# A change to a kernel

A Trainium2 kernel in Tile for eight cores. Each change is traced through the code before it is run; then its result is given, and at the end why.

## The inputs

From the reference program:

~~~python
kernel_name = 'mk_prb_d1_jaxref_r8_53a8ca'
_drawn_inputs = setup_float32
def setup_float32(seed: int=0):
    np.random.seed(seed)
    _w = jnp.asarray
    def _L0_attn_setup():
        import math
        import jax, jax.numpy as jnp
        import numpy as np
        B, T, C, H = (1, 512, 128, 16)
        HD = C // H
        def get_slopes(n):
            def pow2(n):
                start = 2 ** (-2 ** (-(math.log2(n) - 3)))
                return [start * start ** i for i in range(n)]
            if math.log2(n).is_integer():
                return pow2(n)
            cp2 = 2 ** math.floor(math.log2(n))
            return pow2(cp2) + get_slopes(2 * cp2)[0::2][:n - cp2]
        key = jax.random.key(0)
        ks = jax.random.split(key, 5)
        x = jax.random.normal(ks[0], (B, T, C), dtype=jnp.float32)
        mk = lambda k: 0.02 * jax.random.normal(k, (C, C), dtype=jnp.float32)
        return {'x': x, 'Wq': mk(ks[1]), 'bq': jnp.zeros((C,), jnp.float32), 'Wk': mk(ks[2]), 'bk': jnp.zeros((C,), jnp.float32), 'Wv': mk(ks[3]), 'bv': jnp.zeros((C,), jnp.float32), 'Wo': 0.02 / math.sqrt(24) * jax.random.normal(ks[4], (C, C), dtype=jnp.float32), 'bo': jnp.zeros((C,), jnp.float32)}
    _L0_attn_in = _L0_attn_setup()
    def _L0_ffn_setup():
        import jax, jax.numpy as jnp
        import numpy as np
        D_MODEL = 128
        HIDDEN = 512
        NUM_EXPERTS = 8
        TOP_K = 2
        DEPTH = 12
        DEPTH_SCALE = 1.0 / np.sqrt(DEPTH)
        key = jax.random.key(0)
        k_x, k_r, k_g, k_u, k_d = jax.random.split(key, 5)
        s_in = 1.0 / np.sqrt(D_MODEL)
        s_hid = 1.0 / np.sqrt(HIDDEN)
        return {'x': jax.random.normal(k_x, (2, 256, D_MODEL), dtype=jnp.float32), 'Wr': jax.random.normal(k_r, (D_MODEL, NUM_EXPERTS), dtype=jnp.float32) * s_in, 'Wg': jax.random.normal(k_g, (NUM_EXPERTS, D_MODEL, HIDDEN), dtype=jnp.float32) * s_in, 'Wu': jax.random.normal(k_u, (NUM_EXPERTS, D_MODEL, HIDDEN), dtype=jnp.float32) * s_in, 'Wd': jax.random.normal(k_d, (NUM_EXPERTS, HIDDEN, D_MODEL), dtype=jnp.float32) * s_hid}
    _L0_ffn_in = _L0_ffn_setup()
    _d = {'L0_attn_x': _L0_attn_in['x'], 'L0_attn_Wq': _L0_attn_in['Wq'], 'L0_attn_bq': _L0_attn_in['bq'], 'L0_attn_Wk': _L0_attn_in['Wk'], 'L0_attn_bk': _L0_attn_in['bk'], 'L0_attn_Wv': _L0_attn_in['Wv'], 'L0_attn_bv': _L0_attn_in['bv'], 'L0_attn_Wo': _L0_attn_in['Wo'], 'L0_attn_bo': _L0_attn_in['bo'], 'L0_ffn_Wr': _L0_ffn_in['Wr'], 'L0_ffn_Wg': _L0_ffn_in['Wg'], 'L0_ffn_Wu': _L0_ffn_in['Wu'], 'L0_ffn_Wd': _L0_ffn_in['Wd']}
    _x0 = _d['L0_attn_x']
    _d['L0_attn_x'] = jax.random.normal(jax.random.fold_in(jax.random.key(0), 1), (4, 1024, 128), dtype=_x0.dtype)
    del _x0
    return _d
def setup_float32(seed=0):
    import zlib
    import numpy as np
    out = dict(_drawn_inputs(seed))
    spreads = {'L0_attn_bq': (0.0, 0.8),
     'L0_attn_bk': (0.0, 0.8),
     'L0_attn_bv': (0.0, 0.8),
     'L0_attn_bo': (0.0, 0.1)}
    factors = {'L0_attn_Wq': 8.0, 'L0_attn_Wk': 8.0, 'L0_attn_Wv': 8.0, 'L0_attn_Wo': 8.0}
    for name, (base, spread) in spreads.items():
        noise = np.random.default_rng([zlib.crc32(name.encode()), seed]).standard_normal(out[name].shape)
        drawn = base * np.exp(spread * noise) if base else spread * noise
        out[name] = jnp.asarray(drawn.astype(out[name].dtype))
    for name, factor in factors.items():
        out[name] = (out[name] * factor).astype(out[name].dtype)
    return out
def setup_inputs():
    return {k: jnp.asarray(v).astype(jnp.bfloat16) for k, v in setup_float32(0).items()}
~~~

## The kernel

This version passes the check below. Parts that the changes do not touch are left out, as marked.

~~~python
import math
import ml_dtypes
import numpy as np
import concourse.bass as bass
from concourse import mybir
BF = mybir.dt.bfloat16
F32 = mybir.dt.float32
U32 = mybir.dt.uint32
AF = mybir.ActivationFunctionType
ALU = mybir.AluOpType
AX = mybir.AxisListType
NH = 16
HD = 8
SC = 1.0 / math.sqrt(8.0)
CAP = 192
HC = CAP // 2
NBF = ml_dtypes.bfloat16
LMIN = 1e-25
LMAX = 1e30
BIG = 3e38
def input_shard_spec():
    return {"L0_attn_x": (("core_a", "core_b"), None, None)}
def _f32cols(a):
    a = np.ascontiguousarray(a.astype(np.float32))
    return a.view(np.uint16).view(NBF)
def _consts():
    slopes = np.array([2.0 ** (-0.5 * (i + 1)) for i in range(NH)], np.float64) * math.sqrt(8.0)
    s_hi = slopes.astype(NBF)
    s_mid = (slopes - s_hi.astype(np.float64)).astype(NBF)
    cc = np.zeros((4, 1024 + 512), NBF)
    k = np.arange(1024)
    q = 2 * np.arange(512)
    for o, v in ((0, k), (1024, q)):
        cc[0, o : o + len(v)] = 1.0
        cc[1, o : o + len(v)] = (v // 8) * 8 - 1024
        cc[2, o : o + len(v)] = v % 8 + 1
        cc[3, o : o + len(v)] = 1.0
    lw = np.zeros((3, 2, 2, 8, 16), NBF)
    for h in range(8):
        for g in range(2):
            a, b = s_hi[8 * g + h], s_mid[8 * g + h]
            lw[0, 1, g, h, 8:10] = 1.0
            lw[1, 1, g, h, 10:12] = 1.0
            lw[2, 1, g, h, 12:15] = 1.0
            lw[2, 0, g, h, 8:12] = np.array([a, b, a, b])
            lw[0:2, 0, g, h, 12] = -a
    hx = np.zeros((128, 8, 128), NBF)
    for h in range(8):
        hx[16 * h : 16 * h + 16, h] = 1.0
    st = np.zeros((128, CAP + 256), NBF)
    st[:, 0:CAP] = np.arange(CAP)[None, :]
    o = CAP
    st[:, o : o + 128] = (np.arange(128)[:, None] < np.arange(128)[None, :]).astype(np.float32)
    st[:, o + 128 : o + 256] = 1.0
    s2 = np.zeros((128, 8 + 8 + 32), np.float32)
    s2[:, 0:8] = np.arange(8)[None, :]
    s2[:, 8:16] = np.arange(8)[None, :] * CAP
    dyn = np.zeros((2, 128, 64 + 4), NBF)
    for hb in range(2):
        p = np.arange(128)[:, None]
        c = np.arange(64)[None, :]
        dyn[hb, :, 0:64] = np.where(p <= 2 * c + hb, 0.0, -1e30)
        dyn[hb, :, 64:68] = _f32cols(np.tile(np.array([[1.0 - hb, float(hb)]]), (128, 1)))
    fm = np.zeros((2, 128, 1792 + 960), NBF)
    p = np.arange(128)[:, None]
    for hb in range(2):
        fm[hb, :, 0:1792] = np.where(np.arange(1792)[None, :] - 768 <= 2 * p + hb, 0.0, -1e38)
        fm[hb, :, 1792:] = np.where(p <= 2 * (np.arange(960)[None, :] - 448) + hb, 0.0, -1e38)
    return cc, lw, hx, np.eye(128).astype(NBF), st, s2, dyn, fm
def kernel(tc, ins, outs):
    nc = tc.nc
    x = ins["L0_attn_x"]
    out = outs[0]
    cc_np, lw_np, hx_np, id_np, st_np, s2_np, dyn_np, fm_np = _consts()
    lw_d = nc.inline_tensor(lw_np, name="lw_const")
    hx_d = nc.inline_tensor(hx_np, name="hx_const")
    id_d = nc.inline_tensor(id_np, name="id_const")
    cc_d = nc.inline_tensor(cc_np, name="cc_const")
    st_d = nc.inline_tensor(st_np, name="st_const")
    s2_d = nc.inline_tensor(s2_np, name="s2_const")
    dyn_d = nc.inline_tensor(dyn_np, name="dyn_const")
    fm_d = nc.inline_tensor(fm_np, name="fm_const")
    ydr = tc.dram_tile([8 * CAP, 128], BF, name="ydr")
    with (
        tc.sbuf_pool(name="cst", bufs=1) as cst,
        tc.sbuf_pool(name="wk", bufs=4) as wk,
        tc.psum_pool(name="ps", bufs=1) as ps,
    ):
        nc.scalar.preload_act_table_set("exp_and_others")
        x_sb = cst.tile([128, 2, 4, 128], BF, name="x_sb")
        xv = x[0].rearrange("(a p i) c -> p a i c", a=2, i=4)
        nc.sync.dma_start(out=x_sb[:, 0], in_=xv[:, 0])
        warm = cst.tile([128, 512], BF, name="warm")
        wk_p = cst.tile([128, 2, 8, 16], BF, name="wk_p")
        wq_p = cst.tile([128, 2, 2, 8, 16], BF, name="wq_p")
        lw = cst.tile([4, 2, 2, 8, 16], BF, name="lw")
        epsb = cst.tile([128, 1], F32, name="epsb")
        va = [cst.tile([128, 4, 16, 10], BF, name=f"va{a}") for a in range(2)]
        ph = [cst.tile([128, 16, 128], BF, name=f"ph{k}") for k in range(2)]
        nc.vector.memset(warm[:], 0.0)
        nc.vector.memset(lw[0:1], 0.0)
        nc.vector.memset(epsb[:], -0.5)
        nc.vector.memset(wk_p[:], 0.0)
        nc.vector.memset(wq_p[:], 0.0)
        for a in range(2):
            nc.gpsimd.memset(va[a][:, :, :, 8:9], 1.0)
        for k in range(2):
            nc.vector.memset(ph[k][:, :, 0:64], 0.0)
        wps = ps.tile([128, 512], F32, name="wps", tag="gu", bufs=4)
        def keep_warm(k):
            for _ in range(k):
                nc.tensor.matmul(wps[:], warm[:, 0:128], warm[:], start=True, stop=True)
        wqkv = cst.tile([128, 3, 128], BF, name="wqkv")
        cc = cst.tile([4, cc_np.shape[1]], BF, name="cc")
        ident_t = cst.tile([128, 128], BF, name="ident_t")
        ident = ident_t[:]
        hx = cst.tile([128, 8, 128], BF, name="hx")
        nc.scalar.dma_start(out=wqkv[:, 1, :], in_=ins["L0_attn_Wk"][:, :])
        nc.gpsimd.dma_start(out=ident, in_=id_d[:, :])
        nc.sync.dma_start(out=wqkv[:, 0, :], in_=ins["L0_attn_Wq"][:, :])
        nc.scalar.dma_start(out=x_sb[:, 1], in_=xv[:, 1])
        nc.sync.dma_start(out=cc[:], in_=cc_d[:, :])
        nc.sync.dma_start(out=lw[1:4], in_=lw_d[:, :, :, :, :])
        for n, k in enumerate(("bq", "bk")):
            nc.scalar.dma_start(out=lw[0:1, n, :, :, 0:8], in_=ins["L0_attn_" + k][:].rearrange("(o g h d) -> o g h d", o=1, g=2, h=8), allow_slow_non_contiguous=True)
        nc.sync.dma_start(out=hx[:], in_=hx_d[:, :, :])
        nc.sync.dma_start(out=wqkv[:, 2, :], in_=ins["L0_attn_Wv"][:, :])
        pid = nc.gpsimd.partition_id()
        dyn = cst.tile([128, 68], BF, name="dyn")
        nc.gpsimd.dma_start(out=dyn[:], in_=dyn_d[bass.ds(pid % 2, 1), :, :].rearrange("o p f -> p (o f)"))
        cmask = dyn[:, 0:64]
        sel = dyn[:, 64:68].bitcast(F32)
        st = cst.tile([128, st_np.shape[1]], BF, name="st")
        nc.sync.dma_start(out=st[:], in_=st_d[:, :])
        iota = st[:, 0:CAP]
        tri = st[:, CAP : 128 + CAP]
        ones = st[:, 128 + CAP : 256 + CAP]
        one_row = st[0:1, 128 + CAP : 129 + CAP]
        wr = cst.tile([128, 8], BF, name="wr")
        nc.sync.dma_start(out=wr[:], in_=ins["L0_ffn_Wr"][:, :])
        s2 = cst.tile([128, s2_np.shape[1]], F32, name="s2")
        nc.sync.dma_start(out=s2[:], in_=s2_d[:, :])
        iota8 = s2[:, 0:8]
        ecap = s2[:, 8:16]
        wg = cst.tile([128, 8, 512], BF, name="wg")
        wu = cst.tile([128, 8, 512], BF, name="wu")
        wd = cst.tile([128, 8, 4, 128], BF, name="wd")
        bvr = cst.tile([1, 128], BF, name="bvr")
        nc.sync.dma_start(out=bvr[:], in_=ins["L0_attn_bv"][:].rearrange("(o c) -> o c", o=1))
        xq_res = cst.tile([128, 4, 128], BF, name="xq_res")
        x2 = x[0].rearrange("(t p two) c -> two p t c", two=2, p=128)
        wo = cst.tile([128, 128], BF, name="wo")
        bo = cst.tile([128, 128], BF, name="bo")
        gv = ins["L0_ffn_Wg"][:, :, :].rearrange("e p f -> p e f")
        uv = ins["L0_ffn_Wu"][:, :, :].rearrange("e p f -> p e f")
        dv = ins["L0_ffn_Wd"][:, :, :].rearrange("e (k p) c -> p e k c", p=128)
        for e in range(0, 8, 2):
            nc.sync.dma_start(out=wg[:, e : e + 2, :], in_=gv[:, e : e + 2, :])
            nc.sync.dma_start(out=wu[:, e : e + 2, :], in_=uv[:, e : e + 2, :])
            if e == 0:
                nc.sync.dma_start(out=wo[:], in_=ins["L0_attn_Wo"][:, :])
            for ee in (e, e + 1):
                nc.sync.dma_start(out=wd[:, ee], in_=dv[:, ee])
            if e == 0:
                nc.sync.dma_start(out=bo[:], in_=ins["L0_attn_bo"][:].rearrange("(o c) -> o c", o=1).broadcast_to([128, 128]))
        nc.gpsimd.tensor_copy(wk_p[:, :, :, 0:8], wqkv[:, 1, :].rearrange("p (g h d) -> p g h d", g=2, h=8))
        wr2 = cst.tile([128, 2, 8], BF, name="wr2")
        id2 = cst.tile([128, 2, 128], BF, name="id2")
        nc.gpsimd.dma_start(out=xq_res[:], in_=x2[bass.ds(pid % 2, 1)].rearrange("o p t c -> (o p) t c"))
        stats = cst.tile([128, 8, 6], F32, name="stats")
        mv = [cst.tile([128, 4, 2], F32, name=f"mv{a}") for a in range(2)]
        rstd = [cst.tile([128, 4], F32, name=f"rstd{a}") for a in range(2)]
        lnv = [cst.tile([128, 4], F32, name=f"lnv{a}") for a in range(2)]
        xn = cst.tile([128, 8, 128], BF, name="xn")
        xT = [cst.tile([128, 512], BF, name=f"xT{a}") for a in range(2)]
        kT = [cst.tile([128, 2, 512], BF, name=f"kT{a}") for a in range(2)]
        qs = [cst.tile([128, 2, 256], BF, name=f"qs{a}") for a in range(2)]
        qpad = [[cst.tile([128, 8, 128], BF, name=f"qpad{g}_{t}") for t in range(4)] for g in range(2)]
        kps, qps, xps, vps = {}, {}, {}, {}
        def consts(a):
            tg = dict(tag="s", bufs=3) if a == 0 else dict(tag="gu", bufs=4)
            kps[a] = [ps.tile([128, 512], F32, name="kp", **tg) for _ in range(2)]
            qps[a] = ps.tile([128, 2, 256], F32, name="qp", tag="gu", bufs=4)
            for g in range(2):
                nc.tensor.matmul(kps[a][g][:], lw[:, 1, g].rearrange("o h d -> o (h d)"), cc[:, 512 * a : 512 * a + 512], start=True, stop=False, skip_group_check=True)
            for g in range(2):
                nc.tensor.matmul(qps[a][:, g, :], lw[:, 0, g].rearrange("o h d -> o (h d)"), cc[:, 1024 + 256 * a : 1280 + 256 * a], start=(g == 0), stop=False, skip_group_check=True)
        def bn(a, lo, hi):
            for i in range(lo, hi):
                nc.vector.bn_stats(stats[:, 4 * a + i, :], x_sb[:, a, i, :])
        def aggr(a):
            for i in range(4):
                nc.vector.bn_aggr(mv[a][:, i, :], stats[:, 4 * a + i, :])
        def rs(a):
            nc.gpsimd.tensor_scalar_add(lnv[a][:], mv[a][:, :, 1], 1e-5)
            nc.gpsimd.tensor_tensor(rstd[a][:], lnv[a][:], epsb[:].broadcast_to([128, 4]), ALU.pow)
        def scale_x(a, eng):
            for i in range(4):
                eng.tensor_scalar(xn[:, 4 * a + i, :], x_sb[:, a, i, :], mv[a][:, i, 0:1], rstd[a][:, i : i + 1], ALU.subtract, ALU.mult)
        def flip(a):
            xps[a] = ps.tile([128, 4, 128], BF, name="xT_ps", tag="o" if a == 0 else "gu", bufs=1 if a == 0 else 4)
            for i in range(4):
                nc.tensor.transpose(xps[a][:, i, :], xn[:, 4 * a + i, :], ident)
        def flip2(a, cp):
            cp(xT[a][:].rearrange("c (p i) -> c i p", i=4), xps[a][:])
        def proj_k(a):
            for g in range(2):
                nc.tensor.matmul(kps[a][g][:], wk_p[:, g].rearrange("p h d -> p (h d)"), xT[a][:], start=False, stop=True, skip_group_check=True)
        def proj_q(a):
            ev = xT[a][:].rearrange("p (j two) -> p two j", two=2)
            for g in range(2):
                for par in range(2):
                    nc.tensor.matmul(qps[a][:, g, :], wq_p[:, par, g].rearrange("p h d -> p (h d)"), ev[:, par, :], start=False, stop=(par == 1), skip_group_check=True)
        def proj_v(a):
            vps[a] = ps.tile([128, 4, 128], F32, name="vp", tag="gu", bufs=4)
            for i in range(4):
                nc.tensor.matmul(vps[a][:, i, :], xT[a][:, 128 * i : 128 * i + 128], wqkv[:, 2, :], start=True, stop=True)
        def evac_k(a, g, cp):
            cp(kT[a][:, g, :], kps[a][g][:])
        def evac_q(a):
            nc.vector.tensor_copy(qs[a][:], qps[a][:])
        def evac_v(a):
            nc.scalar.copy(va[a][:, :, :, 0:8], vps[a][:].rearrange("p i (h d) -> p i h d", d=8))
        def pad(eng, g, t):
            q = qs[t // 2][:, g, 128 * (t % 2) : 128 * (t % 2) + 128]
            eng.tensor_tensor(qpad[g][t][:], q.rearrange("p (o q) -> p o q", o=1).broadcast_to([128, 8, 128]), hx[:], ALU.mult)
        bvc = cst.tile([128, 1], F32, name="bvc")
        resid = cst.tile([128, 4, 128], F32, name="resid")
        lg = cst.tile([128, 4, 8], F32, name="lg")
        mx = cst.tile([128, 4, 8], F32, name="mx")
        ix = cst.tile([128, 4, 8], U32, name="ix")
        ixf = cst.tile([128, 4, 2], F32, name="ixf")
        oh = cst.tile([128, 4, 2, 8], F32, name="oh")
        sm = cst.tile([128, 4, 8], BF, name="sm")
        base = cst.tile([128, 4, 8], F32, name="base")
        posm = cst.tile([128, 4, 8], F32, name="posm")
        slot = cst.tile([128, 4, 2], F32, name="slot")
        sidx = cst.tile([128, 4, 2], U32, name="sidx")
        ww = cst.tile([128, 4, 2], F32, name="ww")
        mo = [None] * 4
        xn_own = cst.tile([128, 4, 128], BF, name="xn_own")
        pm = cst.tile([128, 8, 4, CAP], BF, name="pm")
        xg = cst.tile([128, 8, CAP], BF, name="xg")
        yg = cst.tile([128, 4, 2, 128], BF, name="yg")
        ydv = ydr[:].rearrange("(e j p) c -> e p j c", j=2, p=HC)
        def route1():
            lg_ps = ps.tile([128, 4, 8], F32, name="lg_ps", tag="gu", bufs=4)
            xo_ps = ps.tile([128, 4, 128], F32, name="xo_ps", tag="gu", bufs=4)
            for t in range(4):
                ev = xT[t // 2][:, 256 * (t % 2) : 256 * (t % 2) + 256].rearrange("p (j two) -> p two j", two=2)
                for par in range(2):
                    nc.tensor.matmul(lg_ps[:, t, :], ev[:, par, :], wr2[:, par, :], start=(par == 0), stop=(par == 1))
            for t in range(4):
                ev = xT[t // 2][:, 256 * (t % 2) : 256 * (t % 2) + 256].rearrange("p (j two) -> p two j", two=2)
                for par in range(2):
                    nc.tensor.matmul(xo_ps[:, t, :], ev[:, par, :], id2[:, par, :], start=(par == 0), stop=(par == 1))
            nc.vector.tensor_copy(lg[:], lg_ps[:])
            for t in range(4):
# ... lines 259 to 264 left out
            nc.vector.tensor_tensor(oh[:], i8b, ixb, ALU.is_equal)
            nc.vector.tensor_tensor(sm[:], oh[:, :, 0, :], oh[:, :, 1, :], ALU.add)
            nc.vector.tensor_copy(xn_own[:], xo_ps[:])
        def route2():
            cum = ps.tile([128, 4, 8], F32, name="cum", tag="gu", bufs=4)
            for t in range(4):
                nc.tensor.matmul(cum[:, t, :], tri, sm[:, t, :], start=True, stop=(t == 0))
                for t2 in range(t):
                    nc.tensor.matmul(cum[:, t, :], ones, sm[:, t2, :], start=False, stop=(t2 == t - 1))
            nc.vector.scalar_tensor_tensor(posm[:], sm[:], -1024.0, cum[:], ALU.mult, ALU.add)
            nc.vector.tensor_scalar_add(posm[:], posm[:], 1024.0)
            ecb = ecap.rearrange("p (a e) -> p a e", a=1).broadcast_to([128, 4, 8])
            nc.vector.tensor_tensor(base[:], cum[:], ecb, ALU.add)
        dl = cst.tile([128, 4], F32, name="dl")
        ex = cst.tile([128, 4], F32, name="ex")
        dn = cst.tile([128, 4], F32, name="dn")
        def route4():
            nc.vector.tensor_tensor(dl[:], mx[:, :, 1], mx[:, :, 0], ALU.subtract)
        def route5():
            nc.scalar.activation(ex[:], dl[:], AF.Exp)
# ... lines 285 to 295 left out
        ]
        def build(e, t):
            (nc.vector if e < 4 else nc.gpsimd).tensor_scalar(pm[:, e, t, :], iota, posm[:, t, e : e + 1], None, ALU.is_equal)
        gps, yps = {}, {}
        def gather(e):
            gp = ps.tile([128, 2, CAP], F32, name="gp", tag="gu", bufs=4)
            for ee in range(2):
                for t in range(4):
                    nc.tensor.matmul(gp[:, ee, :], xn_own[:, t, :], pm[:, e + ee, t, :], start=(t == 0), stop=(t == 3))
            gps[e] = gp
        def gather2(e):
            nc.vector.tensor_copy(xg[:, e : e + 2, :], gps.pop(e)[:])
        hs, gus, sgs = {}, {}, {}
        def chunk_mm(e, m):
            gu = ps.tile([128, 2, CAP], F32, name="gu", tag="gu", bufs=4)
            nc.tensor.matmul(gu[:, 0, :], wg[:, e, 128 * m : 128 * m + 128], xg[:, e, :], start=True, stop=True)
            nc.tensor.matmul(gu[:, 1, :], wu[:, e, 128 * m : 128 * m + 128], xg[:, e, :], start=True, stop=True)
            gus[(e, m)] = gu
        def chunk_act(e, m):
            gu = gus.pop((e, m))
            th = wk.tile([128, CAP], BF, name="th", tag="th", bufs=4)
            nc.scalar.activation(th[:], gu[:, 0, :], AF.Tanh, scale=0.5)
            sg = wk.tile([128, CAP], BF, name="sg", tag="sg", bufs=4)
            nc.vector.scalar_tensor_tensor(sg[:], th[:], 1.0, gu[:, 0, :], ALU.add, ALU.mult)
            sgs[(e, m)] = (sg, gu)
        def chunk_mul(e, m):
            sg, gu = sgs.pop((e, m))
            hh = wk.tile([128, CAP], BF, name="hh", tag="hh", bufs=10)
            nc.vector.tensor_tensor(hh[:], sg[:], gu[:, 1, :], ALU.mult)
            hs[(e, m)] = hh
        def down(e):
            yp = ps.tile([HC, 2, 128], F32, name="yp", tag="gu", bufs=4)
            for j in range(2):
                for m in range(4):
                    nc.tensor.matmul(yp[:, j, :], hs[(e, m)][:, HC * j : HC * j + HC], wd[:, e, m, :], start=(m == 0), stop=(m == 3))
            yps[e] = yp
        def down2(e):
            yp = yps.pop(e)
            ys = wk.tile([HC, 2, 128], BF, name="ys", tag="ys", bufs=3)
            nc.scalar.copy(ys[:], yp[:])
            nc.sync.dma_start(out=ydv[e], in_=ys[:])
        order = [1, 0, 3, 2]
        last_t = order[-1]
        def fetch():
            for t in order:
                for k in range(2):
                    nc.gpsimd.indirect_dma_start(out=yg[:, t, k, :], out_offset=None, in_=ydr[:, :], in_offset=bass.IndirectOffsetOnAxis(ap=sidx[:, t, k : k + 1], axis=0))
        fs = {}
        evs = [cst.tile([128, 8, 128], BF, name=f"every{t}") for t in range(4)]
        fins = [cst.tile([128, 128], BF, name=f"fin{t}") for t in range(4)]
        ov = out.rearrange("b (t p two) c -> t p b (two c)", two=2, p=128)
        def send(t):
            with tc.collective(replica_groups=[list(range(8))], shared_outs=[evs[t][:]], sems=1) as c:
                (recv,) = c.sems
                c.remote_dma_broadcast_einops(evs[t][:], fins[t][:], remote_sem=recv, repeat="R p f -> S p R f")
                c.wait_inc(recv, 16, acquire=[evs[t][:]])
            nc.sync.dma_start(out=ov[t], in_=evs[t][:].rearrange("p (b two) c -> p b (two c)", two=2))
# ... lines 353 to 360 left out
        def emit_s(n):
            t, first, last, kind, i, g, hh = ul[n]
            s = ps.tile([128, 512], F32, name="s", tag="s", bufs=3)
            st_s[n] = s
            kt = kT[i // 4][:, g, 128 * (i % 4) : 128 * (i % 4) + 128]
            if kind == "h":
                nc.tensor.matmul(s[:], kt, qpad[g][t][:, :, 64:128], start=True, stop=False)
                nc.tensor.matmul(s[:], ident, cm.broadcast_to([128, 8, 64]), start=False, stop=True)
            else:
                if kind == "d":
                    nc.tensor.matmul(s[:].rearrange("p (h q) -> p h q", h=4)[:, :, 0:64], ident, cm.broadcast_to([128, 4, 64]), start=True, stop=False, skip_group_check=True)
                nc.tensor.matmul(s[:], kt, qpad[g][t][:, 4 * hh : 4 * hh + 4, :], start=(kind == "f"), stop=True, skip_group_check=True)
        def emit_exp(n):
            t, first, last, kind, i, g, hh = ul[n]
            s = st_s.pop(n)
            if kind == "h":
                p = ph[(t + g) % 2] if False else ph[t % 2][:, 8 * g : 8 * g + 8, :]
                nc.scalar.activation(p[:, :, 64:128], s[:].rearrange("p (h q) -> p h q", h=8), AF.Exp, scale=SC)
            else:
                p = wk.tile([128, 4, 128], BF, name="p", tag="p", bufs=8)
                nc.scalar.activation(p[:], s[:].rearrange("p (h q) -> p h q", h=4), AF.Exp, scale=SC)
            st_p[n] = p
        def emit_pv(n):
            t, first, last, kind, i, g, hh = ul[n]
            if first:
                st_o[t] = ps.tile([128, 16, 9], F32, name="o", tag="o")
            o = st_o[t]
            p = st_p.pop(n)
            for h in range(8 if kind == "h" else 4):
                hd = 8 * g + h if kind == "h" else 8 * g + 4 * hh + h
                nc.tensor.matmul(o[:, hd, :], p[:, h, :], va[i // 4][:, i % 4, hd, 0:9], start=(first and h == 0), stop=True, skip_group_check=True)
        fin_q = []
        good = cst.tile([128, 96], BF, name="good")
        good_l = cst.tile([128, 16], BF, name="good_l")
        def check_route():
            nc.vector.scalar_tensor_tensor(good[:, 64:96], posm[:].rearrange("p t e -> p (t e)"), CAP - 0.5, sm[:].rearrange("p t e -> p (t e)"), ALU.is_lt, ALU.is_equal)
        def check_sums(t, o):
            l = o[:, :, 8:9].rearrange("p h o -> p (h o)")
            nc.vector.tensor_scalar(good_l[:], l, LMIN, None, ALU.is_ge)
            nc.vector.scalar_tensor_tensor(good[:, 16 * t : 16 * t + 16], l, LMAX, good_l[:], ALU.is_le, ALU.mult)
        def poison():
            gs_ps = ps.tile([128, 96], F32, name="gs_ps", tag="gu", bufs=4)
            nc.tensor.matmul(gs_ps[:], ones, good[:], start=True, stop=True)
            gmin = cst.tile([128, 1], F32, name="gmin")
            nc.vector.tensor_reduce(gmin[:], gs_ps[:], AX.X, ALU.min)
            nc.vector.tensor_scalar(pz[:], gmin[:], 127.5, BIG, ALU.is_lt, ALU.mult)
        pz = cst.tile([128, 1], F32, name="pz")
        def finish(t):
            o = st_o.pop(t)
            rec = wk.tile([128, 16, 1], F32, name="rec", tag="rec", bufs=2)
            nc.vector.reciprocal(rec[:], o[:, :, 8:9])
            on = wk.tile([128, 16, 8], BF, name="on", tag="on", bufs=2)
# ... lines 413 to 415 left out
            def f1():
                oT_ps = ps.tile([128, 128], BF, name="oT_ps", tag="gu", bufs=4)
                nc.tensor.transpose(oT_ps[:], on[:].rearrange("p h d -> p (h d)"), ident)
                oT = wk.tile([128, 128], BF, name="oT", tag="oT", bufs=2)
                nc.vector.tensor_scalar_add(oT[:], oT_ps[:], bvc[:])
                box["oT"] = oT
            def f2():
                f_ps = ps.tile([128, 128], F32, name="f_ps", tag="gu", bufs=4)
                nc.tensor.matmul(f_ps[:], box["oT"][:], wo[:], start=True, stop=True)
                if t != last_t:
                    fs[t] = cst.tile([128, 128], F32, name=f"fs{t}")
                    nc.vector.tensor_tensor(fs[t][:], f_ps[:], resid[:, t, :], ALU.add)
                else:
                    fs[t] = f_ps
            fin_q.extend([f1, f2])
            return f1, f2
        def combine(t):
            a = cst.tile([128, 128], F32, name=f"mo{t}")
            base_t = fs[t][:] if t != last_t else resid[:, t, :]
            nc.vector.scalar_tensor_tensor(a[:], yg[:, t, 0, :], ww[:, t, 0:1], base_t, ALU.mult, ALU.add)
            if t != last_t:
                nc.vector.scalar_tensor_tensor(fins[t][:], yg[:, t, 1, :], ww[:, t, 1:2], a[:], ALU.mult, ALU.add)
                send(t)
            else:
                nc.vector.scalar_tensor_tensor(a[:], yg[:, t, 1, :], ww[:, t, 1:2], a[:], ALU.mult, ALU.add)
                mo[t] = a
        n_units = len(ul)
        FIRST = 14
        slot_of = []
        for c in range(32):
            slot_of.append(FIRST + c)
        by_slot = {}
        def at(n, f):
            by_slot.setdefault(n, []).append(f)
# ... lines 450 to 457 left out
        for pr in range(1, 4):
            lo, hi = slot_of[8 * (pr - 1)], slot_of[8 * pr] - 6
            items = [(2 * pr + ee, t) for ee in range(2) for t in range(4)]
            if pr >= 2:
                lo, hi = 9, 10
            for q, it in enumerate(items):
                at(lo + q * (hi - lo) // 8, lambda it=it: build(*it))
            at(slot_of[8 * pr] - 5, lambda pr=pr: gather(2 * pr))
            at(slot_of[8 * pr] - 4, lambda pr=pr: gather2(2 * pr))
        combs = order[:-1]
        for q, t in enumerate(combs):
            at(min(n_units - 1, m_end + 18 + 3 * q), lambda t=t: combine(t))
        def misc_pe():
            bvc_ps = ps.tile([128, 1], F32, name="bvc_ps", tag="gu", bufs=4)
            nc.tensor.matmul(bvc_ps[:], bvr[:], one_row, start=True, stop=True)
            nc.vector.tensor_copy(bvc[:], bvc_ps[:])
        at(1, lambda: [nc.gpsimd.tensor_tensor(resid[:, t, :], xq_res[:, t, :], bo[:], ALU.add) for t in range(4)])
        for t in range(0):
            nc.gpsimd.tensor_tensor(resid[:, t, :], xq_res[:, t, :], bo[:], ALU.add)
        act, dve = nc.scalar.copy, nc.vector.tensor_copy
        at(0, lambda: flip(1))
        at(1, lambda: flip2(1, dve))
        at(2, route1)
        at(3, lambda: consts(1))
        at(4, lambda: proj_q(1))
        at(4, route2)
        at(5, lambda: evac_q(1))
        at(5, lambda: proj_k(1))
        for ee in range(2):
            for t in range(4):
                at(6 + (4 * ee + t) // 2, lambda ee=ee, t=t: build(ee, t))
        at(6, lambda: evac_k(1, 0, act))
        at(7, lambda: evac_k(1, 1, act))
        at(8, lambda: proj_v(1))
        at(9, lambda: evac_v(1))
        at(9, route4)
        at(10, lambda: gather(0))
        at(11, lambda: gather2(0))
        for g in range(2):
            at(12 + 2 * g, lambda g=g: pad(nc.vector, g, 3))
            at(13, lambda g=g: pad(nc.gpsimd, g, 2))
        at(13, route5)
        at(16, misc_pe)
        for q, f in enumerate(late):
            at(30 + 2 * q, f)
        E = mybir.EngineType
        with tc.manual_schedule(engines={E.PE, E.Activation, E.DVE}):
            pvn = 0
            keep_warm(7)
            bn(0, 0, 4)
            aggr(0)
            rs(0)
            consts(0)
            keep_warm(1)
            scale_x(0, nc.vector)
            flip(0)
            flip2(0, act)
            for par in range(2):
                nc.vector.tensor_scalar_mul(wq_p[:, par, :, :, 0:8], wqkv[:, 0, :].rearrange("p (g h d) -> p g h d", g=2, h=8), sel[:, par : par + 1])
            bn(1, 0, 4)
            aggr(1)
            rs(1)
            scale_x(1, nc.gpsimd)
            proj_q(0)
            evac_q(0)
            proj_k(0)
            evac_k(0, 0, act)
            pad(nc.vector, 0, 1)
            evac_k(0, 1, act)
            pad(nc.vector, 1, 1)
            for g in range(2):
                pad(nc.gpsimd, g, 0)
            proj_v(0)
            evac_v(0)
            for par in range(2):
                nc.gpsimd.tensor_scalar_mul(wr2[:, par, :], wr[:], sel[:, par : par + 1])
                nc.gpsimd.tensor_scalar_mul(id2[:, par, :], ident, sel[:, par : par + 1])
            emit_s(0)
            emit_s(1)
            for n in range(n_units):
# ... lines 538 to 564 left out
            while fin_q:
                fin_q.pop(0)()
            nc.vector.scalar_tensor_tensor(fins[last_t][:], fs[last_t][:], pz[:], mo[last_t][:], ALU.add, ALU.add)
        send(last_t)
        seen = cst.tile([1, 8], F32, name="seen")
        nseen = cst.tile([1, 1], F32, name="nseen")
        redo = cst.tile([1, 1], U32, name="redo")
# ... lines 572 to 575 left out
        with tc.If(again != 0, preferred_fallthrough_block=False):
            with tc.sbuf_pool(name="fb", bufs=1) as fb:
                fm = fb.tile([128, 1792 + 960], BF, name="fm")
                nc.gpsimd.dma_start(out=fm[:], in_=fm_d[bass.ds(pid % 2, 1), :, :].rearrange("o p f -> p (o f)"))
                qf = fb.tile([128, 2, 32, 128], BF, name="qf")
                kf = fb.tile([128, 2, 1024], BF, name="kf")
                vf = fb.tile([128, 8, 16, 9], BF, name="vf")
# ... lines 583 to 585 left out
                for a in range(2):
                    nc.vector.tensor_copy(kf[:, :, 512 * a : 512 * a + 512], kT[a][:])
                    nc.vector.tensor_copy(vf[:, 4 * a : 4 * a + 4, :, :], va[a][:, :, :, 0:9])
                rm = fb.tile([128, 2, 32], F32, name="rm")
                with tc.For_i(0, 32) as i:
                    for g in range(2):
                        sb = fb.tile([128, 1024], F32, name="sb", tag="sb", bufs=2)
                        for a in range(2):
                            s = ps.tile([128, 512], F32, name="s", tag="s", bufs=3)
                            nc.tensor.matmul(s[:], qf[:, g, bass.ds(i, 1), :].rearrange("p o q -> p (o q)"), kf[:, g, 512 * a : 512 * a + 512], start=True, stop=True)
                            nc.vector.tensor_tensor(sb[:, 512 * a : 512 * a + 512], s[:], fm[:, bass.ds((3 - i // 8) * 256 + 512 * a, 512)], ALU.add)
                        nc.vector.tensor_reduce(rm[:, g, bass.ds(i, 1)], sb[:], AX.X, ALU.max)
                for g in range(2):
                    for t in range(4):
                        rmt = rm[:, g, 8 * t : 8 * t + 8]
                        mm = fb.tile([128, 8, 16], BF, name="mm", tag="mm", bufs=2)
# ... lines 602 to 604 left out
                        m_ps = ps.tile([128, 128], BF, name="m_ps", tag="gu", bufs=4)
                        nc.tensor.transpose(m_ps[:], mm[:].rearrange("p h d -> p (h d)"), ident)
                        mt = fb.tile([128, 128], BF, name="mt", tag="mt", bufs=2)
                        nc.vector.tensor_copy(mt[:], m_ps[:])
                        mh = fb.tile([128, 8, 128], BF, name="mh", tag="mh", bufs=2)
                        nc.vector.tensor_tensor(mh[:], mt[:].rearrange("p (o q) -> p o q", o=1).broadcast_to([128, 8, 128]), hx[:], ALU.mult)
                        qft = qf[:, g, 8 * t : 8 * t + 8, :]
                        nc.vector.tensor_tensor(qft, qft, mh[:], ALU.add)
                xqf = fb.tile([128, 512], BF, name="xqf")
                for a in range(2):
# ... lines 615 to 618 left out
                oh2 = fb.tile([128, 4, 2, 8], F32, name="oh2")
                cb = fb.tile([128, 4, 8], F32, name="cb")
                acc = fb.tile([128, 4, 128], F32, name="acc")
# ... lines 622 to 626 left out
                with tc.For_i(0, 8) as e:
                    hd = []
                    for m in range(4):
                        gps2 = ps.tile([128, 512], F32, name="g2", tag="gu", bufs=4)
                        ups2 = ps.tile([128, 512], F32, name="u2", tag="gu", bufs=4)
                        nc.tensor.matmul(gps2[:], wg[:, bass.ds(e, 1), 128 * m : 128 * m + 128].rearrange("p o f -> p (o f)"), xqf[:], start=True, stop=True)
                        nc.tensor.matmul(ups2[:], wu[:, bass.ds(e, 1), 128 * m : 128 * m + 128].rearrange("p o f -> p (o f)"), xqf[:], start=True, stop=True)
                        th = fb.tile([128, 512], BF, name="th2", tag="th2", bufs=2)
                        nc.scalar.activation(th[:], gps2[:], AF.Tanh, scale=0.5)
                        nc.vector.scalar_tensor_tensor(th[:], th[:], 1.0, gps2[:], ALU.add, ALU.mult)
                        hh = fb.tile([128, 512], BF, name="hh2", tag="hh2", bufs=5)
                        nc.vector.tensor_tensor(hh[:], th[:], ups2[:], ALU.mult)
                        hd.append(hh)
                    y2 = ps.tile([128, 4, 128], F32, name="y2", tag="gu", bufs=4)
# ... lines 641 to 645 left out
                fo = fb.tile([128, 4, 128], BF, name="fo")
                oa = fb.tile([128, 4, 16, 9], F32, name="oa")
                nc.vector.memset(oa[:], 0.0)
                with tc.For_i(0, 32) as n:
                    o2 = ps.tile([128, 16, 9], F32, name="o2", tag="o")
                    for g in range(2):
                        for hh in range(2):
                            s = ps.tile([128, 512], F32, name="s", tag="s", bufs=3)
# ... lines 654 to 656 left out
                            p2 = fb.tile([128, 4, 128], BF, name="p2", tag="p2", bufs=2)
# ... lines 658 to 663 left out
                for t in range(4):
                    rec = fb.tile([128, 16, 1], F32, name="rec2", tag="rec2", bufs=2)
                    nc.vector.reciprocal(rec[:], oa[:, t, :, 8:9])
                    on = fb.tile([128, 16, 8], BF, name="on2", tag="on2", bufs=2)
                    nc.vector.tensor_tensor(on[:], oa[:, t, :, 0:8], rec[:].broadcast_to([128, 16, 8]), ALU.mult)
                    oT_ps = ps.tile([128, 128], BF, name="oT_ps2", tag="gu", bufs=4)
                    nc.tensor.transpose(oT_ps[:], on[:].rearrange("p h d -> p (h d)"), ident)
                    oT = fb.tile([128, 128], BF, name="oT2", tag="oT2", bufs=2)
                    nc.vector.tensor_scalar_add(oT[:], oT_ps[:], bvc[:])
                    f_ps = ps.tile([128, 128], F32, name="f_ps2", tag="gu", bufs=4)
                    nc.tensor.matmul(f_ps[:], oT[:], wo[:], start=True, stop=True)
                    nc.vector.tensor_tensor(fo[:, t, :], f_ps[:], acc[:, t, :], ALU.add)
                ef = fb.tile([128, 8, 512], BF, name="ef")
# ... lines 677 to 680 left out
                for t in range(4):
                    ev = fb.tile([128, 8, 128], BF, name=f"ef{t}")
# ... lines 683 to 685 left out
~~~

## The check

Each version is built for the chip and then run in the instruction-level simulator with its race detector on. The run must end, and the outputs must be finite and agree with the reference within bounds. A version can fail by a data race, a semaphore race, a deadlock, NaN or inf, wrong values, a read of memory that it has not written, or a refusal by the build. The simulator fills memory that was never written with NaN and refuses most reads of bytes that still belong to an earlier tile. Tile gives a tile its slot at its first write; tiles of one tag take their slots in the order in which the code first writes them, while other ready work may be reordered; a deadlock over slots is found when the kernel is built. The race detector takes semaphore waits and drains, with what follows from them, as order. Queue order serves between TensorE's matmuls and transposes, except in the row-tile case below; on another engine it does not order a compute instruction's write after an earlier compute instruction's read, whatever the distance. It also counts as data races, when nothing orders them, two engines on one PSUM bank and 32-partition quadrant, reads included; two matmuls from different row tiles of one tiling mode into one bank and quadrant; and two Pool instructions in which different Q7 cores both read or both write the same 16 partitions, the cores being counted from each operand's start partition. A wait on an engine's compute instruction covers its earlier compute instructions. Most reads of SBUF or PSUM bytes last written under another tensor's name are refused, padding included.

## Change 1, to the kernel above

~~~diff
--- before.py
+++ after.py
@@ -44,6 +44,7 @@
             lw[2, 1, g, h, 12:15] = 1.0
             lw[2, 0, g, h, 8:12] = np.array([a, b, a, b])
             lw[0:2, 0, g, h, 12] = -a
+    lc = np.concatenate([lw.reshape(3, 512), cc[1:4]], axis=1)
     hx = np.zeros((128, 8, 128), NBF)
     for h in range(8):
         hx[16 * h : 16 * h + 16, h] = 1.0
@@ -66,16 +67,15 @@
     for hb in range(2):
         fm[hb, :, 0:1792] = np.where(np.arange(1792)[None, :] - 768 <= 2 * p + hb, 0.0, -1e38)
         fm[hb, :, 1792:] = np.where(p <= 2 * (np.arange(960)[None, :] - 448) + hb, 0.0, -1e38)
-    return cc, lw, hx, np.eye(128).astype(NBF), st, s2, dyn, fm
+    return lc, hx, np.eye(128).astype(NBF), st, s2, dyn, fm
 def kernel(tc, ins, outs):
     nc = tc.nc
     x = ins["L0_attn_x"]
     out = outs[0]
-    cc_np, lw_np, hx_np, id_np, st_np, s2_np, dyn_np, fm_np = _consts()
-    lw_d = nc.inline_tensor(lw_np, name="lw_const")
+    lc_np, hx_np, id_np, st_np, s2_np, dyn_np, fm_np = _consts()
+    lc_d = nc.inline_tensor(lc_np, name="lc_const")
     hx_d = nc.inline_tensor(hx_np, name="hx_const")
     id_d = nc.inline_tensor(id_np, name="id_const")
-    cc_d = nc.inline_tensor(cc_np, name="cc_const")
     st_d = nc.inline_tensor(st_np, name="st_const")
     s2_d = nc.inline_tensor(s2_np, name="s2_const")
     dyn_d = nc.inline_tensor(dyn_np, name="dyn_const")
@@ -86,24 +86,27 @@
         tc.sbuf_pool(name="wk", bufs=4) as wk,
         tc.psum_pool(name="ps", bufs=1) as ps,
     ):
-        nc.scalar.preload_act_table_set("exp_and_others")
+        nc.scalar.preload_act_table_set("natural_log_exp_and_others")
         x_sb = cst.tile([128, 2, 4, 128], BF, name="x_sb")
         xv = x[0].rearrange("(a p i) c -> p a i c", a=2, i=4)
         nc.sync.dma_start(out=x_sb[:, 0], in_=xv[:, 0])
         warm = cst.tile([128, 512], BF, name="warm")
         wk_p = cst.tile([128, 2, 8, 16], BF, name="wk_p")
         wq_p = cst.tile([128, 2, 2, 8, 16], BF, name="wq_p")
-        lw = cst.tile([4, 2, 2, 8, 16], BF, name="lw")
+        lc = cst.tile([4, 512 + 1536], BF, name="lc")
+        lw = lc[:, 0:512].rearrange("o (n g h d) -> o n g h d", n=2, g=2, h=8)
+        cc = lc[:, 512:2048]
         epsb = cst.tile([128, 1], F32, name="epsb")
         va = [cst.tile([128, 4, 16, 10], BF, name=f"va{a}") for a in range(2)]
         ph = [cst.tile([128, 16, 128], BF, name=f"ph{k}") for k in range(2)]
         nc.vector.memset(warm[:], 0.0)
-        nc.vector.memset(lw[0:1], 0.0)
+        nc.vector.memset(lc[0:1, 0:512], 0.0)
+        nc.vector.memset(lc[0:1, 512:2048], 1.0)
         nc.vector.memset(epsb[:], -0.5)
+        eps5 = cst.tile([128, 1], F32, name="eps5")
+        nc.vector.memset(eps5[:], 1e-5)
         nc.vector.memset(wk_p[:], 0.0)
         nc.vector.memset(wq_p[:], 0.0)
-        for a in range(2):
-            nc.gpsimd.memset(va[a][:, :, :, 8:9], 1.0)
         for k in range(2):
             nc.vector.memset(ph[k][:, :, 0:64], 0.0)
         wps = ps.tile([128, 512], F32, name="wps", tag="gu", bufs=4)
@@ -111,23 +114,23 @@
             for _ in range(k):
                 nc.tensor.matmul(wps[:], warm[:, 0:128], warm[:], start=True, stop=True)
         wqkv = cst.tile([128, 3, 128], BF, name="wqkv")
-        cc = cst.tile([4, cc_np.shape[1]], BF, name="cc")
         ident_t = cst.tile([128, 128], BF, name="ident_t")
         ident = ident_t[:]
         hx = cst.tile([128, 8, 128], BF, name="hx")
-        nc.scalar.dma_start(out=wqkv[:, 1, :], in_=ins["L0_attn_Wk"][:, :])
-        nc.gpsimd.dma_start(out=ident, in_=id_d[:, :])
-        nc.sync.dma_start(out=wqkv[:, 0, :], in_=ins["L0_attn_Wq"][:, :])
-        nc.scalar.dma_start(out=x_sb[:, 1], in_=xv[:, 1])
-        nc.sync.dma_start(out=cc[:], in_=cc_d[:, :])
-        nc.sync.dma_start(out=lw[1:4], in_=lw_d[:, :, :, :, :])
         for n, k in enumerate(("bq", "bk")):
             nc.scalar.dma_start(out=lw[0:1, n, :, :, 0:8], in_=ins["L0_attn_" + k][:].rearrange("(o g h d) -> o g h d", o=1, g=2, h=8), allow_slow_non_contiguous=True)
-        nc.sync.dma_start(out=hx[:], in_=hx_d[:, :, :])
-        nc.sync.dma_start(out=wqkv[:, 2, :], in_=ins["L0_attn_Wv"][:, :])
+        nc.sync.dma_start(out=lc[1:4], in_=lc_d[:, :])
+        nc.gpsimd.dma_start(out=wqkv[:, 1, :], in_=ins["L0_attn_Wk"][:, :])
         pid = nc.gpsimd.partition_id()
         dyn = cst.tile([128, 68], BF, name="dyn")
         nc.gpsimd.dma_start(out=dyn[:], in_=dyn_d[bass.ds(pid % 2, 1), :, :].rearrange("o p f -> p (o f)"))
+        nc.sync.dma_start(out=ident, in_=id_d[:, :])
+        nc.scalar.dma_start(out=x_sb[:, 1], in_=xv[:, 1])
+        nc.sync.dma_start(out=wqkv[:, 0, :], in_=ins["L0_attn_Wq"][:, :])
+        nc.sync.dma_start(out=hx[:], in_=hx_d[:, :, :])
+        nc.sync.dma_start(out=wqkv[:, 2, :], in_=ins["L0_attn_Wv"][:, :])
+        for a in range(2):
+            nc.gpsimd.memset(va[a][:, :, :, 8:9], 1.0)
         cmask = dyn[:, 0:64]
         sel = dyn[:, 64:68].bitcast(F32)
         st = cst.tile([128, st_np.shape[1]], BF, name="st")
@@ -163,10 +166,8 @@
                 nc.sync.dma_start(out=wd[:, ee], in_=dv[:, ee])
             if e == 0:
                 nc.sync.dma_start(out=bo[:], in_=ins["L0_attn_bo"][:].rearrange("(o c) -> o c", o=1).broadcast_to([128, 128]))
-        nc.gpsimd.tensor_copy(wk_p[:, :, :, 0:8], wqkv[:, 1, :].rearrange("p (g h d) -> p g h d", g=2, h=8))
         wr2 = cst.tile([128, 2, 8], BF, name="wr2")
         id2 = cst.tile([128, 2, 128], BF, name="id2")
-        nc.gpsimd.dma_start(out=xq_res[:], in_=x2[bass.ds(pid % 2, 1)].rearrange("o p t c -> (o p) t c"))
         stats = cst.tile([128, 8, 6], F32, name="stats")
         mv = [cst.tile([128, 4, 2], F32, name=f"mv{a}") for a in range(2)]
         rstd = [cst.tile([128, 4], F32, name=f"rstd{a}") for a in range(2)]
@@ -191,6 +192,9 @@
         def aggr(a):
             for i in range(4):
                 nc.vector.bn_aggr(mv[a][:, i, :], stats[:, 4 * a + i, :])
+        def rs0():
+            nc.scalar.activation(lnv[0][:], mv[0][:, :, 1], AF.Ln, bias=eps5[:])
+            nc.scalar.activation(rstd[0][:], lnv[0][:], AF.Exp, scale=-0.5)
         def rs(a):
             nc.gpsimd.tensor_scalar_add(lnv[a][:], mv[a][:, :, 1], 1e-5)
             nc.gpsimd.tensor_tensor(rstd[a][:], lnv[a][:], epsb[:].broadcast_to([128, 4]), ALU.pow)
@@ -440,7 +444,7 @@
                 nc.vector.scalar_tensor_tensor(a[:], yg[:, t, 1, :], ww[:, t, 1:2], a[:], ALU.mult, ALU.add)
                 mo[t] = a
         n_units = len(ul)
-        FIRST = 14
+        FIRST = 16
         slot_of = []
         for c in range(32):
             slot_of.append(FIRST + c)
@@ -459,7 +463,7 @@
             lo, hi = slot_of[8 * (pr - 1)], slot_of[8 * pr] - 6
             items = [(2 * pr + ee, t) for ee in range(2) for t in range(4)]
             if pr >= 2:
-                lo, hi = 9, 10
+                lo, hi = 12, 13
             for q, it in enumerate(items):
                 at(lo + q * (hi - lo) // 8, lambda it=it: build(*it))
             at(slot_of[8 * pr] - 5, lambda pr=pr: gather(2 * pr))
@@ -471,44 +475,46 @@
             bvc_ps = ps.tile([128, 1], F32, name="bvc_ps", tag="gu", bufs=4)
             nc.tensor.matmul(bvc_ps[:], bvr[:], one_row, start=True, stop=True)
             nc.vector.tensor_copy(bvc[:], bvc_ps[:])
-        at(1, lambda: [nc.gpsimd.tensor_tensor(resid[:, t, :], xq_res[:, t, :], bo[:], ALU.add) for t in range(4)])
+        at(12, lambda: [nc.gpsimd.tensor_tensor(resid[:, t, :], xq_res[:, t, :], bo[:], ALU.add) for t in range(4)])
         for t in range(0):
             nc.gpsimd.tensor_tensor(resid[:, t, :], xq_res[:, t, :], bo[:], ALU.add)
         act, dve = nc.scalar.copy, nc.vector.tensor_copy
-        at(0, lambda: flip(1))
-        at(1, lambda: flip2(1, dve))
-        at(2, route1)
-        at(3, lambda: consts(1))
-        at(4, lambda: proj_q(1))
-        at(4, route2)
-        at(5, lambda: evac_q(1))
-        at(5, lambda: proj_k(1))
+        at(0, lambda: scale_x(1, nc.vector))
+        at(1, lambda: flip(1))
+        at(2, lambda: flip2(1, dve))
+        at(4, route1)
+        at(5, lambda: consts(1))
+        at(6, lambda: proj_q(1))
+        at(8, route2)
+        at(8, lambda: proj_k(1))
         for ee in range(2):
             for t in range(4):
-                at(6 + (4 * ee + t) // 2, lambda ee=ee, t=t: build(ee, t))
-        at(6, lambda: evac_k(1, 0, act))
-        at(7, lambda: evac_k(1, 1, act))
-        at(8, lambda: proj_v(1))
-        at(9, lambda: evac_v(1))
-        at(9, route4)
-        at(10, lambda: gather(0))
-        at(11, lambda: gather2(0))
+                at(9 + (4 * ee + t) // 3, lambda ee=ee, t=t: build(ee, t))
+        at(9, lambda: evac_k(1, 0, act))
+        at(10, lambda: evac_k(1, 1, act))
+        at(11, lambda: proj_v(1))
+        at(11, lambda: evac_q(1))
+        at(12, lambda: evac_v(1))
+        at(12, route4)
+        at(13, lambda: gather(0))
+        at(14, lambda: gather2(0))
         for g in range(2):
-            at(12 + 2 * g, lambda g=g: pad(nc.vector, g, 3))
+            at(14 + 2 * g, lambda g=g: pad(nc.vector, g, 3))
             at(13, lambda g=g: pad(nc.gpsimd, g, 2))
         at(13, route5)
-        at(16, misc_pe)
+        at(18, misc_pe)
         for q, f in enumerate(late):
             at(30 + 2 * q, f)
         E = mybir.EngineType
-        with tc.manual_schedule(engines={E.PE, E.Activation, E.DVE}):
+        with tc.manual_schedule(engines={E.PE, E.Activation, E.DVE, E.Pool}):
             pvn = 0
             keep_warm(7)
             bn(0, 0, 4)
             aggr(0)
-            rs(0)
+            rs0()
+            nc.scalar.preload_act_table_set("exp_and_others")
+            nc.vector.tensor_copy(wk_p[:, :, :, 0:8], wqkv[:, 1, :].rearrange("p (g h d) -> p g h d", g=2, h=8))
             consts(0)
-            keep_warm(1)
             scale_x(0, nc.vector)
             flip(0)
             flip2(0, act)
@@ -516,8 +522,9 @@
                 nc.vector.tensor_scalar_mul(wq_p[:, par, :, :, 0:8], wqkv[:, 0, :].rearrange("p (g h d) -> p g h d", g=2, h=8), sel[:, par : par + 1])
             bn(1, 0, 4)
             aggr(1)
+            for par in range(2):
+                nc.gpsimd.tensor_scalar_mul(id2[:, par, :], ident, sel[:, par : par + 1])
             rs(1)
-            scale_x(1, nc.gpsimd)
             proj_q(0)
             evac_q(0)
             proj_k(0)
@@ -525,13 +532,13 @@
             pad(nc.vector, 0, 1)
             evac_k(0, 1, act)
             pad(nc.vector, 1, 1)
+            nc.gpsimd.dma_start(out=xq_res[:], in_=x2[bass.ds(pid % 2, 1)].rearrange("o p t c -> (o p) t c"))
+            for par in range(2):
+                nc.gpsimd.tensor_scalar_mul(wr2[:, par, :], wr[:], sel[:, par : par + 1])
             for g in range(2):
                 pad(nc.gpsimd, g, 0)
             proj_v(0)
             evac_v(0)
-            for par in range(2):
-                nc.gpsimd.tensor_scalar_mul(wr2[:, par, :], wr[:], sel[:, par : par + 1])
-                nc.gpsimd.tensor_scalar_mul(id2[:, par, :], ident, sel[:, par : par + 1])
             emit_s(0)
             emit_s(1)
             for n in range(n_units):
~~~

### Trace

1. The diff, hunk by hunk.
 - `_consts`: `lc` = `lw.reshape(3, 512)` joined with `cc[1:4]`; one inline tensor replaces two.
 - Preload set becomes `natural_log_exp_and_others`.
 - Tile `lc` [4, 2048] BF with views `lw` and `cc`; two row-0 memsets; new `eps5`; the `va` ones memsets move.
 - Loads of Wk and ident change queue; others are reordered.
 - `wk_p` copy moves from Pool to DVE; the `xq_res` DMA moves into the manual block.
 - `rs0()` on ScalarE; `FIRST` 14 to 16; builds for e >= 4 from slot 9 to 12.
 - The `at` table is retimed; Pool joins the manual schedule; `keep_warm(1)` is removed; `scale_x(1)` moves to DVE.

2. Constants. `lw` is (3,2,2,8,16), and 2·2·8·16 = 512; `cc[1:4]` is (3,1536). Joined width is 2048, matching `lc_d` into `lc[1:4]`. Old `cc` row 0 got 1.0 over [0,1024) and [1024,1536), hence everywhere; `memset(lc[0:1, 512:2048], 1.0)` writes the same. Row 0 of `lw` is zeroed, then bq and bk land in `lw[0:1, n, :, :, 0:8]`, a view of the same tile, so the order memset then DMA is tracked. Every byte of the four rows is written before `consts(0)`. The join follows both fill loops. Values are identical to before.

3. Is each `lw`/`cc` operand legal? Stationary `lw[:, 1, g]` gives 4 partitions × 128 contiguous columns; moving `cc[:, 512:1024]` for a=1 is 4 × 512 at unit step. Both start at partition 0 of one tile, and only reads meet there.

4. `rs0`. `mv[0][:, :, 1]` is F32 [128,4] at step 2, bias `eps5` is F32 [128,1] set by DVE. ln(var+1e-5), then exp(-0.5·that), equals the old power -0.5. The Trainium skill (ScalarE: Activation LUTs) says `natural_log_exp_and_others` holds both exp and ln, and warns that a function missing from the active set yields wrong values silently. Ln and Exp run between the first preload and the second, `exp_and_others`, which is placed after `rs0()` in ScalarE's manual order. Later Exp and Tanh are in that set. The quoted exp error, 165 ULP, is tiny against bf16 `xn`. Values hold.

5. Start on DVE: memset `wk_p`, `bn`, `aggr(0)`, the `wk_p` copy (needs the Pool-issued Wk load), `scale_x(0)`, `flip2` on ScalarE, `wq_p` muls (need `sel`). None waits on later PE work. `proj_k(0)` reads `wk_p` after the copy in code order.

6. Pool is now in program order: `id2` muls (ident, dyn), `rs(1)` (`mv[1]` from DVE), `xq_res` DMA, `wr2` (wr load), `pad` g=0,1 for t=0 (`qs[0]`, hx). Does DVE wait on Pool while Pool waits on DVE? `scale_x(1, nc.vector)` at slot 0 needs `rstd[1]`; Pool reaches it after DMA waits and `aggr(1)`, which precedes slot 0 on DVE. No cycle. `evac_q(0)`, feeding the pads, also precedes slot 0.

7. Pool in the slots: at 12, builds for e=4..7 read `posm` from `route2` at 8, and `resid` needs only the `xq_res` and `bo` loads. At 13, `pad(nc.gpsimd, g, 2)` reads `qs[1]`, written by `evac_q(1)` at 11. All producers come earlier. All Pool operands start at partition 0, so Q7 core k touches the same 16 partitions in each.

8. Retimed chain for a=1: scale 0, flip 1, flip2 2, route1 4, consts 5, proj_q 6, route2 then proj_k 8, evac_k 9 and 10, proj_v then evac_q 11, evac_v 12. Each read follows its write: `xT[1]` written at 2, read at 4; `id2` and `wr2` before the loop; `kps[1]` opened at 5, closed at 8, read at 9.

9. PSUM slots of tag `gu`, 4 buffers. Writes in order: wps, qp0, vp0, xT_ps(1), lg_ps, xo_ps, kp, kp, qp1, cum, vp1, gp. Does qp1 kept to slot 11 starve someone? At slot 5, lg_ps and xo_ps have readers already emitted in route1, so they drain. At slot 8 the live set is kp, kp, qp1, cum: exactly 4. Printed uses of wps end at `keep_warm(7)`; a call in the unseen loop cannot be excluded by print, but the old text also held kp, kp, qp and cum together (route2 at 4 before evac_q at 5), so a fifth lasting holder would have blocked it. Then cum is drained by DVE within route2, and both kp by ScalarE. At 11 vp1 takes one of those. At 13 gp has room; `gather2(0)` drains it at 14.

10. Does DVE in order hold the drains? In PSUM, `route2` at 8 reads cum only, which needs PE's `tri`, `ones` and `sm`; `sm` came in route1. PE's proj_k follows cum and waits on nothing held by DVE. ScalarE evac_k waits proj_k only. The chain ends.

11. Attention units. For order 1,0,3,2, t=1 covers key blocks 0..3, so `kT[1]` is first needed by t=3, at about unit 20 if `ul` is in that order (its lines are left out). `evac_k` at 9 and 10 precede that. `pad(nc.vector, g, 3)` at 14 and 16 precede unit 20, less the prefetch of two, 18.

12. Experts: `build(ee,t)` at 9..11 with (4·ee+t)//3 = 0,0,0,1,1,1,2,2; `gather(0)` 13, `gather2(0)` 14, first chunk slot 16. Pair 1: lo=16, hi=24-6=18, builds 16 and 17, `gather(2)` 19, `gather2(2)` 20. Pair 3 gathers at 35, chunks from 40. `route4` at 12 precedes `route5` at 13. Combines shift with `m_end` (left out) but stay clamped at `n_units - 1`, and `fs[t]` for t=1,0,3 comes from the finish queue.

13. `bvc` is written by `misc_pe`, moved from 16 to 18; `f1` reads it. If `f1` of t=1 were emitted at slot 16 or 17, it would read unwritten bytes. t=1 has 8+4+2 = 14 units, so its last PV is unit 13 plus the unprinted lag. The loop that calls `finish` and pops `fin_q` is left out; this stays open and nothing printed shows a failure.

14. Space: `lc` is 4096 B per partition where `lw` and `cc` took 1024 + 3072; only the small `eps5` is added. DMAs: Wk through Pool is plain bf16 with no cast, and ident through sync likewise.

15. Weighing. No race, cycle or value change appears in the printed lines. The riskiest new access is the late `misc_pe` against `f1`; next comes qp1's longer hold, closed by the drains of cum in `route2` and of kp at 9 and 10. The forecast is a pass, with an unwritten read of `bvc` as the main alternative.

Verdict before the run: it passes the check (chance of passing: 77 in 100).

### Result

The version read memory that it had not written, or went out of bounds.

~~~text
concourse.bass_interp.WorkerFailure: Worker process crashed during simulation: 1 (exit code 1), 2 (exit code 1), 3 (exit code 1), 4 (exit code 1), 5 (exit code 1), 6 (exit code 1), 7 (exit code 1), 8 (exit code 1)
Worker 1 raised RuntimeError: Attempt to read data for sbuf tensor bvc_203 (id: 55) accessed memory that's uninitialized
(The other workers' errors are in this exception's `raised`, and on stderr.)
~~~

## Why change 1 failed

Another version passed the same check. Against the failing version:

~~~diff
--- before.py
+++ after.py
@@ -502,7 +502,7 @@
             at(14 + 2 * g, lambda g=g: pad(nc.vector, g, 3))
             at(13, lambda g=g: pad(nc.gpsimd, g, 2))
         at(13, route5)
-        at(18, misc_pe)
+        at(15, misc_pe)
         for q, f in enumerate(late):
             at(30 + 2 * q, f)
         E = mybir.EngineType
~~~

The message names `bvc`. Its only printed writer is `misc_pe`, by `nc.vector.tensor_copy(bvc[:], bvc_ps[:])`. The change moved that call from `at(16, misc_pe)` to `at(18, misc_pe)`. The printed reader in the main path is `f1`, `nc.vector.tensor_scalar_add(oT[:], oT_ps[:], bvc[:])`, queued by `finish(t)` through `fin_q`.

Both are DVE instructions, and DVE is in `manual_schedule`, so they keep the order in which the code emits them. The repair changes only the slot of this call and passes, so a read of `bvc` is emitted before `misc_pe` at 18 but not before it at 15; by `order` it is the `f1` of the first finished tile, t=1. Nothing has written `bvc` by then, so there is no producer to wait for, and the simulator refuses the read. The exact slot of that `f1` is not printed. The passing kernel was protected because 16 came early enough.

The repair, `at(15, misc_pe)`, emits the write before that read, so the ordinary dependency holds: a cure, not a silencing. That decisive rule, emission order, comes from the code; the refusal comes from the message.

A chip would be harmed too (not run): by the code's order `f1` would add whatever SBUF bytes stood there in place of the bias from `bv`, and the later write would come too late for that tile.

The trace in hindsight. Step 13 had the right pair, "If `f1` of t=1 were emitted at slot 16 or 17, it would read unwritten bytes", and then left it open: "nothing printed shows a failure". Step 15 took that as a pass. The printed code pointed the other way. Step 13's own count, 14 units for t=1 ending at unit 13, puts its `finish` soon after slot 13 if the unprinted `ul` follows `order`. `FIRST` and the expert slots moved by two, but the attention units did not move, so `misc_pe` went later while its reader stayed. That the unprinted lag covered two more slots was assumed. The earlier value 16 showed only that 16 was safe.

Step 8 lists "route2 then proj_k 8", which agrees with the diff. Step 9's claim that the old text held the same four `gu` tiles together is true: `cum` was written at slot 4, and old `evac_q(1)` came at 5, as the step says. The new hold of `qp` lasts until 11, which step 15 weighs; the failure does not turn on that.

To carry over. When a change moves a one-time write of a constant later in a hand-ordered schedule, find its first reader's slot and check that the write is still emitted before it; a read emitted before the write has no producer to wait for.
